# A change to a kernel

A Trainium2 kernel in Tile for eight cores. Each change is traced through the code before it is run; then its result is given, and at the end why.

## The inputs

From the reference program:

~~~python
kernel_name = 'mk_xattn_ffn_d1_seqx_r4_02fcbf'
~~~

The reference program's inputs, by name, type and shape, before any split over the cores:

~~~text
x: bfloat16 [8, 256, 256]
ctx_1024: bfloat16 [8, 77, 256]
L0_xattn_wq: bfloat16 [256, 1024]
L0_xattn_wk: bfloat16 [256, 1024]
L0_xattn_wv: bfloat16 [256, 1024]
L0_xattn_wo: bfloat16 [1024, 256]
L0_xattn_bo: bfloat16 [256]
L0_xattn_w1: bfloat16 [256, 1024]
L0_xattn_b1: bfloat16 [1024]
L0_xattn_w2: bfloat16 [1024, 256]
L0_xattn_b2: bfloat16 [256]
L0_xattn_ln1_g: bfloat16 [256]
L0_xattn_ln1_b: bfloat16 [256]
L0_xattn_ln2_g: bfloat16 [256]
L0_xattn_ln2_b: bfloat16 [256]
L0_ffn_router_weight: bfloat16 [16, 256]
L0_ffn_e_bias: bfloat16 [16]
L0_ffn_gate_w: bfloat16 [16, 128, 256]
L0_ffn_up_w: bfloat16 [16, 128, 256]
L0_ffn_down_w: bfloat16 [16, 256, 128]
L0_ffn_sh_gate_w: bfloat16 [256, 256]
L0_ffn_sh_up_w: bfloat16 [256, 256]
L0_ffn_sh_down_w: bfloat16 [256, 256]
~~~

## The kernel

This version passes the check below.

~~~python
from concourse import mybir
from concourse.libnrt import (
    PhysicalAddress,
    get_dma_mask_from_physical,
    logical_to_physical_core_id,
)
BF = mybir.dt.bfloat16
F32 = mybir.dt.float32
ACT = mybir.ActivationFunctionType
ALU = mybir.AluOpType
AX = mybir.AxisListType
EPS = 1e-5
NK = 77
def input_shard_spec():
    return {
        "x": (("core_a", "core_b", "hbm"), None, None),
        "ctx_1024": (("core_a", "core_b", "hbm"), None, None),
    }
def kernel(tc, ins, outs):
    nc = tc.nc
    out = outs[0]
    full = lambda v: v[tuple(slice(None) for _ in v.shape)]
    x, ctx = full(ins["x"]), full(ins["ctx_1024"])
    W = {k[len("L0_xattn_"):]: full(v) for k, v in ins.items() if k.startswith("L0_xattn_")}
    Fw = {k[len("L0_ffn_"):]: full(v) for k, v in ins.items() if k.startswith("L0_ffn_")}
    with tc.sbuf_pool(name="const", bufs=1) as cp, tc.sbuf_pool(name="work", bufs=1) as wp, \
            tc.sbuf_pool(name="rot", bufs=4) as rp, tc.psum_pool(name="ps", bufs=7) as pp, \
            tc.psum_pool(name="pw", bufs=1) as pw:
        T = range(2)
        v, s, g, pe = nc.vector, nc.scalar, nc.gpsimd, nc.tensor
        Eng = mybir.EngineType
        def ps(shape, dt=F32, name="ps"):
            return pp.tile(shape, dt, name=name, tag="ps")
        def wtile(shape, dt, name):
            return wp.tile(shape, dt, name=name)
        xt = wtile([128, 2, 256], BF, "xt")
        ct = wtile([NK, 256], BF, "ct")
        rows = [cp.tile([4, 128], BF, name=f"rows{i}") for i in T]
        wk, wq, wv, w1 = (wtile([128, 2, 1024], BF, n) for n in ("wk", "wq", "wv", "w1"))
        wo, w2 = (wtile([128, 8, 256], BF, n) for n in ("wo", "w2"))
        wo_heads = W["wo"].rearrange("(i r w d) n -> r w d i n", i=4, r=2, w=2)
        def row(eng, w, dst):
            eng.dma_start(out=dst, in_=w.rearrange("(a p) -> a p", p=128))
        def wload(eng, w, t):
            eng.dma_start(out=t[:], in_=w.rearrange("(a p) n -> p a n", p=128))
        bob, b2b = cp.tile([128, 256], BF, name="bob"), cp.tile([128, 256], BF, name="b2b")
        b1r = cp.tile([128, 128], BF, name="b1r")
        v.memset(b1r[:], 0.0)
        row(g, W["ln1_g"], rows[0][0:2])
        row(g, W["ln1_b"], rows[0][2:4])
        nc.sync.dma_start(out=ct[:], in_=ctx[0])
        s.dma_start(out=xt[:], in_=x[0].rearrange("(p t) d -> p t d", t=2))
        def spread_row(w, dst):
            nc.sync.dma_start(out=dst[:], in_=w.unsqueeze(0).to_broadcast([128, 256]))
        for h in range(2):
            c = slice(h * 512, h * 512 + 512)
            nc.sync.dma_start(out=wk[:, :, c], in_=W["wk"].rearrange("(a p) n -> p a n", p=128)[:, :, c])
        for h in range(2):
            c = slice(h * 512, h * 512 + 512)
            nc.sync.dma_start(out=wq[:, :, c], in_=W["wq"].rearrange("(a p) n -> p a n", p=128)[:, :, c])
        for w, t in (("wv", wv), ("wo", wo), ("w1", w1), ("w2", w2)):
            if w == "wo":
                for r in range(2):
                    for o in range(2):
                        nc.sync.dma_start(out=wo[64 * r:64 * r + 64, o::2, :], in_=wo_heads[r, o])
            else:
                wload(nc.sync, W[w], t)
            if w == "wv":
                spread_row(W["bo"], bob)
            if w == "wo":
                spread_row(W["b2"], b2b)
                row(nc.sync, W["ln2_g"], rows[1][0:2])
                row(nc.sync, W["ln2_b"], rows[1][2:4])
                row(nc.sync, W["b1"], b1r[0:8])
        eb = wtile([128, 16], BF, "eb")
        nc.sync.dma_start(out=eb[:], in_=Fw["e_bias"].unsqueeze(0).to_broadcast([128, 16]))
        gT = wtile([128, 2, 18 * 128], BF, "gT")
        uT = wtile([128, 2, 18 * 128], BF, "uT")
        dT = wtile([128, 18 * 256], BF, "dT")
        rwT = wtile([128, 2, 16], BF, "rwT")
        gw = Fw["gate_w"].rearrange("e i h -> (e i) h")
        uw = Fw["up_w"].rearrange("e i h -> (e i) h")
        nc.sync.dma_start_transpose(out=rwT[:], in_=Fw["router_weight"])
        nc.sync.dma_start_transpose(out=gT[:, :, 2048:], in_=Fw["sh_gate_w"])
        nc.sync.dma_start_transpose(out=uT[:, :, 2048:], in_=Fw["sh_up_w"])
        nc.sync.dma_start_transpose(out=gT[:, :, 0:2048], in_=gw)
        nc.sync.dma_start_transpose(out=uT[:, :, 0:2048], in_=uw)
        nc.sync.dma_start_transpose(out=dT[:, 4096:].rearrange("p (a b) -> p a b", a=2), in_=Fw["sh_down_w"])
        nc.sync.dma_start_transpose(out=dT[:, 0:4096].unsqueeze(1), in_=Fw["down_w"].rearrange("e h i -> (e h) i"))
        sched = tc.manual_schedule(engines={Eng.SP, Eng.PE, Eng.Activation, Eng.Pool, Eng.DVE})
        sched.__enter__()
        ones = cp.tile([128, 128], BF, name="ones")
        v.memset(ones[:], 1.0)
        ident = cp.tile([128, 128], BF, name="ident")
        g.memset(ident[:], 0.0)
        g.affine_select(out=ident[:], in_=ident[:], compare_op=ALU.not_equal, fill=1.0, base=0,
                        pattern=[[-1, 128]], channel_multiplier=1)
        vf1 = cp.tile([128, 4], F32, name="vf1")
        vf2 = cp.tile([128, 4], F32, name="vf2")
        epst = cp.tile([128, 2], F32, name="epst")
        v.memset(epst[:, 0:1], EPS)
        v.memset(epst[:, 1:2], EPS * EPS)
        mt = cp.tile([128, 8, 64], BF, name="mt")
        rn, rnh = cp.tile([128, 2, 16], F32, name="rn"), cp.tile([128, 2, 16], BF, name="rnh")
        sel = cp.tile([128, 8, 16], BF, name="sel")
        v.memset(sel[:], 0.0)
        self_ = sel[:].rearrange("p a b -> p (a b)")
        v.memset(self_[0:64, 0:127:18], 1.0)
        v.memset(self_[64:128, 1:128:18], 1.0)
        bst = cp.tile([128, 4, 9], F32, name="bst")
        g.memset(bst[:], 0.0)
        g.memset(bst[:, :, 8:9], 256 * EPS)
        nhalf = cp.tile([128, 1], F32, name="nhalf")
        g.memset(nhalf[:], -0.5)
        every = [[wtile([128, 4, 256], BF, f"every{t}{i}") for i in range(2)] for t in T]
        for e in every[0] + every[1]:
            g.memset(e[:], 0.0)
        tie = cp.tile([128, 16], F32, name="tie")
        for i in range(16):
            g.memset(tie[:, i:i + 1], -i * 1e-30)
        warm = pw.tile([128, 256], F32, name="warm", tag="w")
        def fill(n):
            for _ in range(n):
                pe.matmul(warm[:, 0:128], ones[:], ones[:], start=True, stop=True)
        def stats(mv, src, npart):
            st = rp.tile([128, 6], F32, name="st")
            v.bn_stats(st[0:npart], src)
            return lambda: v.bn_aggr(mv, st[0:npart])
        def transposed(src, npart, pool=pp, tag="ps"):
            pt = pool.tile([128, 2, 128], BF, name="pt", tag=tag)
            for kt in range(2):
                pe.transpose(pt[:, kt, 0:npart], src[0:npart, kt * 128:(kt + 1) * 128], ident[0:npart, 0:npart])
            return pt
        def columns(dst, r):
            n = dst.shape[1]
            p = ps([128, n], BF)
            pe.transpose(p[:], r[0:n], ident[0:n, 0:n])
            return lambda: v.tensor_copy(dst[:], p[:])
        def affine(dst, pt, vf, n):
            for kt in range(2):
                v.tensor_scalar(dst[:, kt, :], pt[:, kt, 0:n], vf[:, kt:kt + 1], vf[:, 2 + kt:3 + kt],
                                op0=ALU.mult, op1=ALU.add)
        def affine_s(dst, pt, vf, n):
            for kt in range(2):
                s.activation(dst[:, kt, :], pt[:, kt, 0:n], ACT.Identity, scale=vf[:, kt:kt + 1],
                             bias=vf[:, 2 + kt:3 + kt])
        mvc = wtile([128, 2], F32, "mvc")
        mvx = wtile([128, 2, 2], F32, "mvx")
        sdc, rc = wtile([128, 1], F32, "sdc"), wtile([128, 1], F32, "rc")
        sdx, rx = wtile([128, 2, 2], F32, "sdx"), wtile([128, 2, 2], F32, "rx")
        fill(30)
        stats(mvc[0:NK], ct[:], NK)()
        s.activation(sdc[0:NK], mvc[0:NK, 1:2], ACT.Sqrt, bias=epst[0:NK, 0:1])
        a0 = stats(mvx[:, 0, :], xt[:, 0, :], 128)
        v.reciprocal(rc[0:NK], sdc[0:NK])
        a0()
        def qdeviation(t):
            s.activation(sdx[:, 1, t:t + 1], mvx[:, t, 1:2], ACT.Sqrt, bias=epst[:, 1:2], scale=1.0 + EPS)
        qdeviation(0)
        kz = wtile([128, 256], BF, "kz")
        v.tensor_scalar(kz[0:NK], ct[:], mvc[0:NK, 0:1], rc[0:NK], op0=ALU.subtract, op1=ALU.mult)
        a1 = stats(mvx[:, 1, :], xt[:, 1, :], 128)
        knT = wtile([128, 2, NK], BF, "knT")
        qnT = wtile([128, 2, 256], BF, "qnT")
        pq, xq = {}, {}
        columns(vf1, rows[0])()
        v.reciprocal(rx[:, 1, 0:1], sdx[:, 1, 0:1])
        a1()
        pk = [pp.tile([128, 128], BF, name="pk", tag="ps") for _ in T]
        for kt in T:
            pe.transpose(pk[kt][:, 0:NK], kz[0:NK, kt * 128:(kt + 1) * 128], ident[0:NK, 0:NK])
        s.activation(knT[:, 0, :], pk[0][:, 0:NK], ACT.Identity, scale=vf1[:, 0:1], bias=vf1[:, 2:3])
        qdeviation(1)
        fill(4)
        def qnormal(t):
            qz = wtile([128, 256], BF, f"qz{t}")
            v.tensor_scalar(qz[:], xt[:, t, :], mvx[:, t, 0:1], rx[:, 1, t:t + 1], op0=ALU.subtract, op1=ALU.mult)
            pq[t] = [ps([128, 128], BF) for _ in T]
            for kt in T:
                pe.transpose(pq[t][kt][:], qz[:, kt * 128:(kt + 1) * 128], ident[:])
        def qaffine(t):
            c = slice(t * 128, (t + 1) * 128)
            s.activation(qnT[:, 0, c], pq[t][0][:], ACT.Identity, scale=vf1[:, 0:1], bias=vf1[:, 2:3])
            v.tensor_scalar(qnT[:, 1, c], pq[t][1][:], vf1[:, 1:2], vf1[:, 3:4], op0=ALU.mult, op1=ALU.add)
        def xnormal(t):
            xq[t] = wtile([128, 256], F32, f"xq{t}")
            g.tensor_scalar(xq[t][:], xt[:, t, :], mvx[:, t, 0:1], rx[:, 0, t:t + 1], op0=ALU.subtract, op1=ALU.mult)
        def proj(w, h):
            p = ps([128, 512])
            for kt in range(2):
                pe.matmul(p[0:NK, :], knT[:, kt, :], w[:, kt, h * 512:(h + 1) * 512], start=kt == 0, stop=kt == 1)
            return p
        heads = lambda ap: ap.rearrange("p (h d) -> p h d", d=64)
        kss, kr = wtile([128, 16], F32, "kss"), wtile([128, 16], F32, "kr")
        kn, vsb = wtile([128, 16, 64], BF, "kn"), wtile([128, 1024], BF, "vsb")
        ksq = wtile([128, 8, NK], BF, "ksq")
        def ksquare(h):
            p = ps([128, 4, NK])
            for j in range(4):
                m = 4 * h + j
                for kt in range(2):
                    pe.matmul(p[:, j, :], wk[:, kt, m * 128:(m + 1) * 128], knT[:, kt, :], start=kt == 0, stop=kt == 1)
            return lambda: s.activation(ksq[:, 4 * h:4 * h + 4], p[:], ACT.Square)
        qnormal(0)
        v.tensor_scalar(knT[:, 1, :], pk[1][:, 0:NK], vf1[:, 1:2], vf1[:, 3:4], op0=ALU.mult, op1=ALU.add)
        v.reciprocal(rx[:, 1, 1:2], sdx[:, 1, 1:2])
        sq0 = ksquare(0)
        sq1 = ksquare(1)
        qnormal(1)
        qaffine(0)
        s.activation(sdx[:, 0, :], mvx[:, :, 1], ACT.Sqrt, bias=epst[:, 0:1])
        sq0()
        qaffine(1)
        v.reciprocal(rx[:, 0, :], sdx[:, 0, :])
        sq1()
        xnormal(0)
        xnormal(1)
        xqb = [wtile([128, 256], BF, f"xqb{t}") for t in T]
        xtb = [wtile([128, 256], F32, f"xtb{t}") for t in T]
        qsb, qsq, qn = (wtile([128, 8, 256], BF, n) for n in ("qsb", "qsq", "qn"))
        def qproj(t, i, copy=s.copy):
            p = ps([128, 4, 128])
            for j in range(4):
                m = i * 4 + j
                for kt in range(2):
                    pe.matmul(p[:, j, :], wq[:, kt, m * 128:(m + 1) * 128], qnT[:, kt, t * 128:(t + 1) * 128],
                              start=kt == 0, stop=kt == 1)
            copy(qsb[:, 4 * i:4 * i + 4, t * 128:(t + 1) * 128], p[:])
        def qsquare(eng, t, i):
            c = (slice(None), slice(4 * i, 4 * i + 4), slice(t * 128, (t + 1) * 128))
            eng.tensor_mul(qsq[c], qsb[c], qsb[c])
        def kscale(h):
            v.scalar_tensor_tensor(kn[0:NK, h * 8:h * 8 + 8],
                                   kr[0:NK, h * 8:h * 8 + 8].unsqueeze(2).to_broadcast([NK, 8, 64]), 1e12,
                                   heads(pk[h][0:NK]), op0=ALU.min, op1=ALU.mult)
        def vproj(h):
            p = proj(wv, h)
            s.copy(vsb[0:NK, h * 512:(h + 1) * 512], p[0:NK])
        res = {}
        def residual(t):
            res[t] = ps([128, 256], name=f"res{t}")
            pe.matmul(res[t][:], ident[:], xqb[t][:], start=True, stop=False)
        knf = kn[:].rearrange("p h d -> p (h d)")
        def mtile(h, copy):
            mp = ps([128, 4, 64])
            for j in range(4):
                for r in T:
                    hd_ = 8 * h + 4 * (j // 2) + 2 * r + j % 2
                    c = slice(hd_ * 64, hd_ * 64 + 64)
                    pe.matmul(mp[64 * r:64 * r + 64, j, :], vsb[0:NK, c], knf[0:NK, c], start=True, stop=True,
                              tile_position=(0, 64 * r))
            return lambda: copy(mt[:, 4 * h:4 * h + 4, :], mp[:])
        pk = {0: proj(wk, 0)}
        qproj(0, 0, v.tensor_copy)
        qsquare(v, 0, 0)
        qproj(0, 1)
        kp = ps([128, 16])
        for m in range(8):
            pe.matmul(kp[0:NK, :], ksq[:, m, :], sel[:, m, :], start=m == 0, stop=m == 7)
        s.activation(kss[0:NK], kp[0:NK], ACT.Sqrt)
        v.reciprocal(kr[0:NK], kss[0:NK])
        qproj(1, 0)
        kscale(0)
        qsquare(v, 0, 1)
        qsquare(g, 1, 0)
        qproj(1, 1)
        pk[1] = proj(wk, 1)
        kscale(1)
        vproj(0)
        qsquare(v, 1, 1)
        vproj(1)
        for t in T:
            g.tensor_add(xqb[t][:], xq[t][:], bob[:])
        sp = {}
        def qsum(t):
            sp[t] = ps([128, 16])
            for m in range(8):
                pe.matmul(sp[t][:], qsq[:, m, t * 128:(t + 1) * 128], sel[:, m, :], start=m == 0, stop=m == 7)
        def qroot(t):
            s.activation(rn[:, t, :], sp[t][:], ACT.Sqrt)
        wf = wtile([128, 8, 256], BF, "wf")
        def wfold(h):
            fp = [ps([128, 2, 256], name=f"fp{r}") for r in T]
            for i in T:
                for w in T:
                    for r in T:
                        o = 4 * h + 2 * i + w
                        k = slice(64 * r, 64 * r + 64)
                        pe.matmul(fp[r][64 * w:64 * w + 64, i, :], mt[k, o, :], wo[k, o, :], start=True, stop=True,
                                  tile_position=(64 * r, 64 * w))
            return [lambda copy, r=r: copy(wf[:, 4 * h + r:4 * h + 4:2, :], fp[r][:]) for r in T]
        def qscale(t, i):
            p = ps([128, 4, 128], BF)
            for j in range(4):
                m = i * 4 + j
                for w in T:
                    h = 2 * m + w
                    pe.transpose(p[64 * w:64 * w + 64, j, :], rnh[:, t, h:h + 1].to_broadcast([128, 64]), ident[:],
                                 tile_position=(0, 64 * w))
            c = (slice(None), slice(4 * i, 4 * i + 4), slice(t * 128, (t + 1) * 128))
            return lambda: v.tensor_mul(qn[c], p[:], qsb[c])
        def attn(t, ms=(0, 2, 1, 3, 4, 6, 5, 7)):
            for m in ms:
                pe.matmul(res[t][:], qn[:, m, t * 128:(t + 1) * 128], wf[:, m, :], start=False, stop=m == 7)
        def ln_stats(i, src, pool, between=lambda: None):
            mv = rp.tile([128, 2], F32, name="mv")
            v.bn_stats(bst[:, i, 0:6], src)
            between()
            v.bn_aggr(mv[:], bst[:, i])
            ri = rp.tile([128, 1], F32, name="ri")
            if pool:
                g.tensor_tensor(ri[:], mv[:, 1:2], nhalf[:], op=ALU.pow)
            else:
                s.activation(ri[:], mv[:, 1:2], ACT.Sqrt)
            return mv, ri
        def ln_apply(src, name, mv, ri, *where, late=False):
            z = wtile([128, 256], BF, name)
            v.tensor_scalar(z[:], src[:], mv[:, 0:1], ri[:], op0=ALU.subtract, op1=ALU.mult)
            return z if late else transposed(z, 128, *where)
        def ln_center(src, name, mv):
            c = wtile([128, 256], BF, name)
            v.tensor_scalar_sub(c[:], src[:], mv[:, 0:1])
            return c
        def ln_scale(ri, name):
            d = wtile([128, 128], BF, name)
            v.tensor_scalar_mul(d[:], ident[:], ri[:])
            return d
        def turned(c, d, pool, tag):
            p = pool.tile([128, 2, 128], F32, name="pt", tag=tag)
            for kt in range(2):
                pe.matmul(p[:, kt, :], c[:, kt * 128:(kt + 1) * 128], d[:], start=True, stop=True)
            return p
        def mlp_norm(t, kt, eng, p):
            xnT[t] = xnT.get(t) or wtile([128, 2, 128], BF, f"xnT{t}")
            if eng is s:
                s.activation(xnT[t][:, kt, :], p, ACT.Identity, scale=vf2[:, kt:kt + 1], bias=vf2[:, 2 + kt:3 + kt])
            else:
                v.tensor_scalar(xnT[t][:, kt, :], p, vf2[:, kt:kt + 1], vf2[:, 2 + kt:3 + kt],
                                op0=ALU.mult, op1=ALU.add)
        hp = {}
        def mlp_bias(t, i):
            hp[t, i] = ps([128, 4, 128])
            pe.matmul(hp[t, i][:], b1r[:], ident[:, 4 * i:4 * i + 4].unsqueeze(2).to_broadcast([128, 4, 128]),
                      start=True, stop=False)
        def mlp_in(t, i, n=1):
            p = hp[t, i]
            for kt in range(2):
                for j in range(4):
                    m = 4 * i + j
                    pe.matmul(p[:, j, :], w1[:, kt, m * 128:(m + 1) * 128], xnT[t][:, kt, :],
                              start=False, stop=kt == 1 and j == 3)
            w = 4 // n
            for c in range(0, 4, w):
                s.activation(hT[t][:, 4 * i + c:4 * i + c + w], p[:, c:c + w], ACT.Gelu)
        rb, x1, po = {}, {}, {}
        def mlp_skip(t):
            rb[t] = wtile([128, 256], BF, f"rb{t}")
            v.tensor_add(rb[t][:], res[t][:], xtb[t][:])
        def mlp_out(t, ms=range(8)):
            po[t] = po.get(t) or ps([128, 256])
            for m in ms:
                pe.matmul(po[t][:], hT[t][:, m, :], w2[:, m, :], start=m == 0, stop=False)
        def mlp_base(t):
            pe.matmul(po[t][:], ident[:], rb[t][:], start=False, stop=True)
        def mlp_keep(t):
            x1[t] = wtile([128, 256], F32, f"x1{t}")
            s.copy(x1[t][:], po[t][:])
        def moe_hidden(t, pt, copy):
            hd = wtile([128, 2, 128], BF, f"hd{t}")
            copy(hd[:], pt[:])
            return hd
        def logits(t):
            for kt in range(2):
                pe.matmul(lp[:, t, :], hd[t][:, kt, :], rwT[:, kt, :], start=kt == 0, stop=kt == 1)
        eb2 = cp.tile([128, 16], F32, name="eb2")
        cw = [wtile([128, 16], BF, f"cw{t}") for t in T]
        def route(t):
            f = lambda shape, n: wtile(shape, F32, f"{n}{t}")
            sg, sc, key, wr = (f([128, 16], n) for n in ("sg", "sc", "key", "wr"))
            su, mx = f([128, 4, 2], "su"), f([128, 4, 2], "mx")
            g1, g2, cmp = f([128, 4], "g1"), f([128, 4], "g2"), f([128, 4, 4], "cmp")
            top, ws = f([128, 8], "top"), f([128, 1], "ws")
            s.activation(sg[:], lp[:, t, :], ACT.Tanh, scale=0.5)
            yield
            v.tensor_add(sc[:], sg[:], eb2[:])
            yield
            s4 = sc[:].rearrange("p (g a b) -> p g a b", a=2, b=2)
            v.tensor_tensor(su[:], s4[:, :, :, 0], s4[:, :, :, 1], op=ALU.add)
            v.tensor_tensor(mx[:], s4[:, :, :, 0], s4[:, :, :, 1], op=ALU.max)
            yield
            v.tensor_tensor(g2[:], su[:, :, 0], su[:, :, 1], op=ALU.max)
            v.tensor_tensor(g1[:], mx[:, :, 0], mx[:, :, 1], op=ALU.add)
            yield
            v.tensor_tensor(g1[:], g1[:], g2[:], op=ALU.max)
            v.tensor_scalar_add(sg[:], sg[:], 1.0)
            yield
            v.tensor_tensor(cmp[:], g1[:].unsqueeze(1).to_broadcast([128, 4, 4]),
                            g1[:].unsqueeze(2).to_broadcast([128, 4, 4]), op=ALU.is_gt)
            yield
            v.tensor_reduce(g2[:], cmp[:], axis=AX.X, op=ALU.add)
            yield
            v.scalar_tensor_tensor(key[:].rearrange("p (g a) -> p g a", a=4),
                                   g2[:].unsqueeze(2).to_broadcast([128, 4, 4]), 1.5,
                                   sc[:].rearrange("p (g a) -> p g a", a=4), op0=ALU.is_lt, op1=ALU.mult)
            yield
            v.tensor_add(key[:], key[:], tie[:])
            yield
            v.max(top[:], key[:])
            yield
            v.scalar_tensor_tensor(wr[:], key[:], top[:, 3:4], sg[:], op0=ALU.is_ge, op1=ALU.mult, accum_out=ws[:])
            yield
            v.tensor_scalar(ws[:], ws[:], 2e-20, None, op0=ALU.add)
            yield
            v.reciprocal(ws[:], ws[:])
            yield
            v.tensor_scalar(cw[t][:], wr[:], ws[:], 2.5, op0=ALU.mult, op1=ALU.mult)
        def adv(*rs, n=1):
            for _ in range(n):
                for r in rs:
                    next(r, None)
        hu = [wtile([128, 18, 128], BF, f"hu{t}") for t in T]
        hw = [wtile([128, 16, 128], BF, f"hw{t}") for t in T]
        yo = [wtile([128, 256], BF, f"yo{t}") for t in T]
        def moe_in(t, qd, eng=None, between=lambda: None, after=lambda: None):
            es = [16, 17] if qd == 4 else range(qd * 4, qd * 4 + 4)
            n = len(es)
            gp, up = ps([128, 4, 128]), ps([128, 4, 128])
            for p, wt in ((gp, gT), (up, uT)):
                for j, e in enumerate(es):
                    for kt in range(2):
                        pe.matmul(p[:, j, :], wt[:, kt, e * 128:(e + 1) * 128], hd[t][:, kt, :],
                                  start=kt == 0, stop=kt == 1)
                if p is gp:
                    between()
            sl = rp.tile([128, 4, 128], BF, name="sl", bufs=6)
            s.activation(sl[:, 0:n], gp[:, 0:n], ACT.Silu)
            dst = hu[t][:, es[0]:es[0] + n]
            after()
            if eng:
                us = rp.tile([128, 4, 128], BF, name="us")
                s.copy(us[:, 0:n], up[:, 0:n])
                return lambda: eng.tensor_mul(dst, us[:, 0:n], sl[:, 0:n])
            return lambda: v.tensor_mul(dst, up[:, 0:n], sl[:, 0:n])
        def moe_out(t, steps, n=1):
            w = 256 // n
            y = [ps([128, w], name=f"y{t}{c}") for c in range(n)]
            for es in steps:
                for c in range(n):
                    for e in es:
                        src = hu if e >= 16 else hw
                        pe.matmul(y[c][:], src[t][:, e, :], dT[:, e * 256 + c * w:e * 256 + (c + 1) * w],
                                  start=e == steps[0][0], stop=e == steps[-1][-1])
            def add():
                for c in range(n):
                    o = slice(c * w, (c + 1) * w)
                    v.tensor_add(yo[t][:, o], y[c][:], x1[t][:, o])
            return add
        qsum(0)
        ma = mtile(0, s.copy)
        qsum(1)
        residual(0)
        qroot(0)
        ma()
        qroot(1)
        v.reciprocal(rn[:, 0, :], rn[:, 0, :])
        v.tensor_scalar_min(rnh[:, 0, :], rn[:, 0, :], 1e12)
        v.reciprocal(rn[:, 1, :], rn[:, 1, :])
        v.tensor_scalar_min(rnh[:, 1, :], rn[:, 1, :], 1e12)
        mtile(1, s.copy)()
        wa = wfold(0)
        wa[0](s.copy)
        for t in T:
            g.tensor_add(xtb[t][:], xt[:, t, :], b2b[:])
        wa[1](v.tensor_copy)
        qscale(0, 0)()
        qscale(0, 1)()
        wa = wfold(1)
        wa[0](s.copy)
        wa[1](s.copy)
        qscale(1, 0)()
        cf = columns(vf2, rows[1])
        dummy = wtile([128, 2], F32, "dummy")
        st, pt, hd, xnT = {}, {}, {}, {}
        hT = [wtile([128, 8, 128], BF, f"hT{t}") for t in T]
        attn(0)
        qm = qscale(1, 1)
        st[0] = ln_stats(0, res[0][:], True, cf)
        s.activation(dummy[:, 0:1], epst[:, 0:1], ACT.Gelu)
        qm()
        cz = ln_center(res[0], "z20", st[0][0])
        residual(1)
        attn(1, (0, 2, 1, 3))
        mlp_bias(0, 0)
        mlp_bias(0, 1)
        attn(1, (4, 6, 5, 7))
        mlp_bias(1, 0)
        dg = ln_scale(st[0][1], "d20")
        half = [ps([128, 128]), pw.tile([128, 128], F32, name="half", tag="w")]
        for kt in range(2):
            pe.matmul(half[kt][:], cz[:, kt * 128:(kt + 1) * 128], dg[:], start=True, stop=True)
        mlp_norm(0, 1, s, half[1][:])
        mlp_norm(0, 0, v, half[0][:])
        st[1] = ln_stats(1, res[1][:], True)
        mlp_skip(0)
        cz = ln_center(res[1], "z21", st[1][0])
        mlp_in(0, 0, 2)
        mlp_in(0, 1)
        mlp_bias(1, 1)
        dg = ln_scale(st[1][1], "d21")
        mlp_skip(1)
        mlp_out(0, range(4))
        pt[1] = turned(cz, dg, pw, "w")
        for kt in range(2):
            mlp_norm(1, kt, v, pt[1][:, kt, :])
        mlp_out(0, range(4, 8))
        mlp_base(0)
        mlp_in(1, 0, 2)
        mlp_in(1, 1)
        s.activation(dummy[:, 1:2], epst[:, 0:1], ACT.Silu)
        st[0] = ln_stats(2, po[0][:], True)
        cz = ln_center(po[0], "z30", st[0][0])
        v.tensor_scalar(eb2[:], eb[:], 2.0, 1.0, op0=ALU.mult, op1=ALU.add)
        mlp_out(1, range(4))
        dg = ln_scale(st[0][1], "d30")
        pt[0] = turned(cz, dg, pp, "ps")
        mlp_out(1, range(4, 8))
        mlp_base(1)
        hd[0] = moe_hidden(0, pt[0], v.tensor_copy)
        st[1] = ln_stats(3, po[1][:], True)
        lp = pw.tile([128, 2, 16], F32, name="lp", tag="w")
        logits(0)
        r0, r1 = route(0), route(1)
        adv(r0)
        m04 = moe_in(0, 4)
        mlp_keep(0)
        adv(r0, n=3)
        cz = ln_center(po[1], "z31", st[1][0])
        adv(r0)
        dg = ln_scale(st[1][1], "d31")
        adv(r0)
        m00 = moe_in(0, 0, eng=g)
        m00()
        adv(r0, n=1)
        def hidden1():
            hd[1] = moe_hidden(1, turned(cz, dg, pp, "ps"), s.copy)
        m01 = moe_in(0, 1, eng=g, between=hidden1, after=lambda: (logits(1), adv(r1)))
        m01()
        adv(r0, n=3)
        m02 = moe_in(0, 2, eng=g)
        mlp_keep(1)
        m02()
        bs = [wtile([128, 16, 128], BF, f"bs{t}") for t in T]
        cwd = [[nc.dram_tensor(f"cw_rows{t}{h}", [8, 128], BF) for h in range(2)] for t in T]
        def put(t, h):
            nc.sync.dma_start(out=full(cwd[t][h]).rearrange("e t -> t e"), in_=cw[t][:, 8 * h:8 * h + 8])
        def spread(t, h):
            nc.sync.dma_start(out=bs[t][:, 8 * h:8 * h + 8],
                              in_=full(cwd[t][h]).unsqueeze(0).to_broadcast([128, 8, 128]))
        def weigh(t, qd, eng=v):
            e = slice(4 * qd, 4 * qd + 4)
            eng.tensor_mul(hw[t][:, e], hu[t][:, e], bs[t][:, e])
        adv(r0, r1, n=6)
        put(0, 0)
        put(0, 1)
        m03 = moe_in(0, 3, eng=g)
        m03()
        adv(r1, n=20)
        m10 = moe_in(1, 0)
        put(1, 0)
        spread(0, 0)
        put(1, 1)
        spread(0, 1)
        spread(1, 0)
        spread(1, 1)
        m04()
        m10()
        m11 = moe_in(1, 1, eng=g)
        m11()
        m12 = moe_in(1, 2, eng=g)
        m12()
        m13 = moe_in(1, 3, eng=v)
        m14 = moe_in(1, 4, eng=v)
        weigh(0, 0)
        weigh(0, 1)
        m13()
        weigh(0, 2)
        weigh(0, 3)
        m14()
        ov = out.rearrange("b (p t) d -> t p b d", t=2)
        coll = tc.collective(replica_groups=[list(range(8))], shared_outs=[e[:] for e in every[0] + every[1]], sems=4)
        cc = coll.__enter__()
        def gather(t):
            near, far = cc.sems[2 * t], cc.sems[2 * t + 1]
            parts = ((near, slice(1, 4)), (far, slice(4, 8)))
            nc.sync.dma_start(out=ov[t][:, 0], in_=yo[t][:])
            for arm in tc.SwitchCoreId([Eng.Pool], n=128):
                rank = arm.logical % 8
                phys = [logical_to_physical_core_id(arm.logical - rank + r, arm.node_id_4, trn_type="TRN2")
                        for r in range(8)]
                masks = [get_dma_mask_from_physical(p, phys[0]) for p in phys]
                root = PhysicalAddress.from_phys(phys[0])
                if rank > 0:
                    cc.remote_dma(every[t][rank // 4][:, rank % 4, :], yo[t][:], remote_sem=(near, far)[rank // 4],
                                  pid=root.pnc, routing_id=root.rid, dma_engine_mask=masks[rank])
                else:
                    if t == 0:
                        cc.wait_entry_barrier(synchronizes=[e[:] for e in every[0] + every[1]])
                    for i, (sem, r) in enumerate(parts):
                        cc.wait_inc(sem, sum(m.bit_count() for m in masks[r]), acquire=[every[t][i][:]])
            for i, (sem, r) in enumerate(parts):
                nc.sync.dma_start(out=ov[t][:, r], in_=every[t][i][:, r.start % 4:4])
        y0 = moe_out(0, [[16, 17, *range(16)]])
        weigh(1, 0)
        weigh(1, 1)
        y0()
        gather(0)
        weigh(1, 2)
        weigh(1, 3)
        moe_out(1, [[16, 17, *range(8)], range(8, 16)], 2)()
        gather(1)
        coll.__exit__(None, None, None)
        sched.__exit__(None, None, None)
~~~

## The check

Each version is built for the chip and then run in the instruction-level simulator with its race detector on. The run must end, and the outputs must be finite and agree with the reference within bounds. A version can fail by a data race, a semaphore race, a deadlock, NaN or inf, wrong values, a read of memory that it has not written, or a refusal by the build. The simulator fills memory that was never written with NaN and refuses most reads of bytes that still belong to an earlier tile. Tile gives a tile its slot at its first write; tiles of one tag take their slots in the order in which the code first writes them, while other ready work may be reordered; a deadlock over slots is found when the kernel is built.

## Change 1, to the kernel above

~~~diff
--- before.py
+++ after.py
@@ -71,7 +71,10 @@
                 spread_row(W["b2"], b2b)
                 row(nc.sync, W["ln2_g"], rows[1][0:2])
                 row(nc.sync, W["ln2_b"], rows[1][2:4])
-                row(nc.sync, W["b1"], b1r[0:8])
+                b1_rows = W["b1"].rearrange("(i j p) -> i j p", i=2, p=128)
+                for i in range(2):
+                    nc.sync.dma_start(out=b1r[:].rearrange("(a b p) n -> b a p n", a=2, p=32)[i][:, 0:4],
+                                      in_=b1_rows[i].unsqueeze(0).to_broadcast([2, 4, 128]))
         eb = wtile([128, 16], BF, "eb")
         nc.sync.dma_start(out=eb[:], in_=Fw["e_bias"].unsqueeze(0).to_broadcast([128, 16]))
         gT = wtile([128, 2, 18 * 128], BF, "gT")
@@ -238,8 +241,7 @@
             s.copy(vsb[0:NK, h * 512:(h + 1) * 512], p[0:NK])
         res = {}
         def residual(t):
-            res[t] = ps([128, 256], name=f"res{t}")
-            pe.matmul(res[t][:], ident[:], xqb[t][:], start=True, stop=False)
+            pe.matmul(res[t][:], ident[:], xqb[t][:], start=False, stop=False)
         knf = kn[:].rearrange("p h d -> p (h d)")
         def mtile(h, copy):
             mp = ps([128, 4, 64])
@@ -299,9 +301,10 @@
                                  tile_position=(0, 64 * w))
             c = (slice(None), slice(4 * i, 4 * i + 4), slice(t * 128, (t + 1) * 128))
             return lambda: v.tensor_mul(qn[c], p[:], qsb[c])
-        def attn(t, ms=(0, 2, 1, 3, 4, 6, 5, 7)):
+        def attn(t, ms):
+            res[t] = res.get(t) or ps([128, 256], name=f"res{t}")
             for m in ms:
-                pe.matmul(res[t][:], qn[:, m, t * 128:(t + 1) * 128], wf[:, m, :], start=False, stop=m == 7)
+                pe.matmul(res[t][:], qn[:, m, t * 128:(t + 1) * 128], wf[:, m, :], start=m == 0, stop=m == 7)
         def ln_stats(i, src, pool, between=lambda: None):
             mv = rp.tile([128, 2], F32, name="mv")
             v.bn_stats(bst[:, i, 0:6], src)
@@ -338,10 +341,13 @@
                 v.tensor_scalar(xnT[t][:, kt, :], p, vf2[:, kt:kt + 1], vf2[:, 2 + kt:3 + kt],
                                 op0=ALU.mult, op1=ALU.add)
         hp = {}
-        def mlp_bias(t, i):
-            hp[t, i] = ps([128, 4, 128])
-            pe.matmul(hp[t, i][:], b1r[:], ident[:, 4 * i:4 * i + 4].unsqueeze(2).to_broadcast([128, 4, 128]),
-                      start=True, stop=False)
+        def mlp_bias():
+            for q in range(4):
+                k = slice(32 * q, 32 * q + 32)
+                hp[q // 2, q % 2] = pw.tile([128, 4, 128], F32, name="hp", tag="w") if q == 3 else ps([128, 4, 128])
+                pe.matmul(hp[q // 2, q % 2][:], b1r[k],
+                          ident[k, 32 * q:32 * q + 4].unsqueeze(2).to_broadcast([32, 4, 128]),
+                          start=True, stop=False, tile_position=(32 * q, 0))
         def mlp_in(t, i, n=1):
             p = hp[t, i]
             for kt in range(2):
@@ -458,7 +464,6 @@
         qsum(0)
         ma = mtile(0, s.copy)
         qsum(1)
-        residual(0)
         qroot(0)
         ma()
         qroot(1)
@@ -471,45 +476,42 @@
         wa[0](s.copy)
         for t in T:
             g.tensor_add(xtb[t][:], xt[:, t, :], b2b[:])
-        wa[1](v.tensor_copy)
+        wa[1](s.copy)
         qscale(0, 0)()
         qscale(0, 1)()
         wa = wfold(1)
         wa[0](s.copy)
-        wa[1](s.copy)
-        qscale(1, 0)()
-        cf = columns(vf2, rows[1])
+        wa[1](v.tensor_copy)
         dummy = wtile([128, 2], F32, "dummy")
         st, pt, hd, xnT = {}, {}, {}, {}
         hT = [wtile([128, 8, 128], BF, f"hT{t}") for t in T]
-        attn(0)
-        qm = qscale(1, 1)
+        attn(0, (0, 2, 1, 3))
+        residual(0)
+        cf = columns(vf2, rows[1])
+        attn(0, (4, 6, 5, 7))
         st[0] = ln_stats(0, res[0][:], True, cf)
         s.activation(dummy[:, 0:1], epst[:, 0:1], ACT.Gelu)
-        qm()
+        qm = [qscale(1, 0), qscale(1, 1)]
+        qm[0]()
         cz = ln_center(res[0], "z20", st[0][0])
+        mlp_bias()
+        attn(1, (0, 2, 1, 3))
+        dg = ln_scale(st[0][1], "d20")
+        half = turned(cz, dg, pp, "ps")
+        qm[1]()
         residual(1)
-        attn(1, (0, 2, 1, 3))
-        mlp_bias(0, 0)
-        mlp_bias(0, 1)
         attn(1, (4, 6, 5, 7))
-        mlp_bias(1, 0)
-        dg = ln_scale(st[0][1], "d20")
-        half = [ps([128, 128]), pw.tile([128, 128], F32, name="half", tag="w")]
-        for kt in range(2):
-            pe.matmul(half[kt][:], cz[:, kt * 128:(kt + 1) * 128], dg[:], start=True, stop=True)
-        mlp_norm(0, 1, s, half[1][:])
-        mlp_norm(0, 0, v, half[0][:])
+        mlp_norm(0, 0, v, half[:, 0, :])
+        mlp_norm(0, 1, s, half[:, 1, :])
         st[1] = ln_stats(1, res[1][:], True)
         mlp_skip(0)
         cz = ln_center(res[1], "z21", st[1][0])
         mlp_in(0, 0, 2)
         mlp_in(0, 1)
-        mlp_bias(1, 1)
         dg = ln_scale(st[1][1], "d21")
         mlp_skip(1)
         mlp_out(0, range(4))
-        pt[1] = turned(cz, dg, pw, "w")
+        pt[1] = turned(cz, dg, pp, "ps")
         for kt in range(2):
             mlp_norm(1, kt, v, pt[1][:, kt, :])
         mlp_out(0, range(4, 8))
~~~

### Trace

1. The hunks in diff order.
 - b1 load: one DMA into `b1r[0:8]` becomes two DMAs on the sync queue into a split-partition view of `b1r`.
 - `residual`: loses its tile creation and uses `start=False`.
 - `attn`: creates `res[t]` (tag `ps`) and starts the group at `m == 0`.
 - `mlp_bias`: four K=32 matmuls at `tile_position=(32 * q, 0)`; three `hp` tiles in `ps`, the fourth in `pw` tag `w`.
 - Main sequence: `residual(0)` moves, the `wf` copies swap engines, and `qscale(1, 0)`, `cf` and `mlp_bias` are reordered. `half` and `pt[1]` become `ps` tiles from `turned`.

2. Accumulation into `res`. `attn(0, (0, 2, 1, 3))` issues m=0 first with `start=True` over all 128x256, so bits are cleared and set. m=2, 1, 3 add, then `residual(0)` adds `ident.T @ xqb`, then 4, 6, 5, 7 add, with `stop` at 7. Each term enters once. The transpose of `columns(vf2, ...)` lies between them but owns another tile, hence another bank. For t=1, m=0 also comes first and `residual(1)` comes before 4, 6, 5, 7. `xqb` is written by the Pool adds much earlier. The first `ln_stats` read follows m=7 in both cases. The sums are right.

3. Readiness of `qn` and `wf`. `attn(0, ...)` m=0..3 needs `wf` 0..3, written by two scalar copies (`4*0+r:4:2`), and m=4..7 needs the second `wfold`, copied by scalar and by `v.tensor_copy`. Both engines may read PSUM and write bf16 to SBUF. `attn(1, (0, 2, 1, 3))` needs `qn[:, 0:4]` of t=1, produced by `qm[0]()`; m=4..7 needs `qm[1]()`, which stands before them. On vector the order is bn_stats, `cf`, bn_aggr, `qm[0]`, center, `ln_scale`, `qm[1]`. The tensor queue puts both `qscale(1, .)` and the first half of `attn(1)` before `turned`, and nothing in that list waits for `attn(1, (4, ...))`. No cycle.

4. Does tag `ps` run out of its 7 slots? First writes after the second `wfold`: res0, cf, q10, q11, hp00, hp01, hp10, res1, half.
 - By hp10, the older `fp` tiles are released by their copies, and the live set is at most res0, cf, q10, q11, hp00, hp01, hp10, which is 7.
 - res1 needs one release: cf, whose vector copy precedes and needs only res0's statistics, or q10 through `qm[0]()`.
 - half needs the other of those two. The live set then is res0, q11, hp00, hp01, hp10, res1, half: exactly 7.
 - po0 is next. By then q11 was freed by `qm[1]`, hp00 and hp01 by Gelu, half by the two `mlp_norm` reads, and res0 by `mlp_skip(0)`.
 - pt[1] follows with spare slots.
 Slots come from a free pool: in the old order res0 already stayed live across more than seven later `ps` tiles, so strict rotation is not the rule. It fits with none to spare.

5. Tag `w` has one slot. `warm` was last written by `fill(4)`. hp11 takes the slot and is last read by the Gelu in `mlp_in(1, 1)`. `lp` is first written by `logits(0)`, later on the tensor queue, and that Gelu depends on nothing after it. `half` and `pt[1]` no longer use the tag. This closes.

6. Two readers of `half`. `mlp_norm(0, 0, v, half[:, 0, :])` and `mlp_norm(0, 1, s, half[:, 1, :])` read one bank from two engines; the old code had two banks. The Trainium skill's PSUM page says such simultaneous reads collide. Tile, however, orders any same-bank pair of two engines within a tensor, so scalar waits for vector. `turned` issues two `start=True` groups into disjoint columns; the second clears bits, not data, and neither group adds afterwards. No collision remains.

7. `mlp_bias` arithmetic. q=0: partitions 0..31, `ident[0:32, 0:4]`. q=1: 32..63 with columns 32..35. q=3: 96..127 with columns 96..99. Output column block j receives row 32q+j of `b1r`, so those rows must hold b1 row 4*(q%2)+j, and the other 28 rows are zeroed by `v.memset(b1r[:], 0.0)`. Row tiles at 0/32/64/96 are legal positions and match the operands' start partitions. Each of these four row tiles has its own bank, which is enough to keep them apart. Later `mlp_in` matmuls add with `start=False` onto set bits. The arithmetic is right provided the rows hold what they should.

8. Who writes those rows? The destination is `b1r[:].rearrange("(a b p) n -> b a p n", a=2, p=32)[i][:, 0:4]`, with b=2. After `[i]` the dims are a (2), p (4), n (128), at flat partition 64a+32i+p. For i=0 the intended partitions are 0..3 and 64..67; for i=1, 32..35 and 96..99. The source `b1_rows[i]` is [4, 128] broadcast to [2, 4, 128]: rows 0..3 for i=0, 4..7 for i=1. Since q=2a+i, the intended contents agree with step 7, and the shapes agree.

9. Is that destination addressed as intended? Its pattern is [64 rows, 2], [1 row, 4], [1, 128]: the second dim steps a whole partition and is not the leading one. The Trainium skill's page on DMA states that for an SBUF-side DMA the partition comes from dim 0 only and later steps run inside that partition's row; such a pattern builds, runs and puts data in unrelated SBUF bytes. The exemption there is for a destination walked through a DGE shape register, and no printed line sets one up. Every other SBUF destination in the kernel takes its partitions from one leading slice: `row` writes `[a, p]`, and `wo[64 * r:64 * r + 64, ...]` is split by hand over r.

10. Consequence with numbers. For i=0, a=0: p=0 lands at partition 0, correctly. p=1 lands 128 elements (256 bytes) further in partition 0, beyond the 256-byte row of `b1r`; p=2 and p=3 lie further still. The same happens at partitions 64, 32 and 96. Rows 1..3 of each quadrant of `b1r` then keep the memset zero, so hidden blocks m=1, 2, 3, 5, 6, 7 lose their bias, and 768 bytes in whatever follows `b1r` at four partitions are overwritten. The rows are finite, so the result is a finite error before Gelu, carried into both token tiles. If the simulator instead walks the flat index, the rows come out as in step 8 and nothing else stands against the version.

11. Weighing. Slots, accumulation groups, bank sharing and queue order all close. The remaining fault is the split-partition DMA destination, met first at the b1 load. By the stated rule it gives missing bias values on every schedule; a refusal by the build is less likely, since the rule says such a pattern builds. The forecast is wrong values, with real weight on a pass should the simulator follow the flat pattern.

Verdict before the run: it gives wrong values (chance of passing: 45 in 100).

### Result

The version read memory that it had not written, or went out of bounds.

~~~text
concourse.bass_interp.WorkerFailure: Worker process crashed during simulation: 1 (exit code 1), 2 (exit code 1), 3 (exit code 1), 4 (exit code 1), 5 (exit code 1), 6 (exit code 1), 7 (exit code 1), 8 (exit code 1)
Worker 1 raised ValueError: b1r_121: access pattern [[8192, 2], [1, 512]] at element offset 0, with 2-byte elements, spans bytes [0, 1024) of each partition, counted from the tensor's first byte there, but the tensor's bytes there are [0, 256). On trn2 a run past the end does not wrap into the next partition: it lands on whatever is allocated after the tensor in the same one. Keep the access inside the tensor, or allocate one tensor that covers the whole range
(The other workers' errors are in this exception's `raised`, and on stderr.)
~~~

## Trying a fix

Steps 9 and 10 found this. `[[8192, 2], [1, 512]]` is their pattern for `i == 0`: 64 rows of 128 elements, then four 128-element rows merged, hence bytes `[0, 1024)` against `[0, 256)`. The `i == 1` load repeats it; each quadrant needs its own leading partition slice.

~~~diff
--- before.py
+++ after.py
@@ -73,7 +73,6 @@
                 row(nc.sync, W["ln2_b"], rows[1][2:4])
                 b1_rows = W["b1"].rearrange("(i j p) -> i j p", i=2, p=128)
-                for i in range(2):
-                    nc.sync.dma_start(out=b1r[:].rearrange("(a b p) n -> b a p n", a=2, p=32)[i][:, 0:4],
-                                      in_=b1_rows[i].unsqueeze(0).to_broadcast([2, 4, 128]))
+                for q in range(4):
+                    nc.sync.dma_start(out=b1r[32 * q:32 * q + 4], in_=b1_rows[q % 2])
         eb = wtile([128, 16], BF, "eb")
         nc.sync.dma_start(out=eb[:], in_=Fw["e_bias"].unsqueeze(0).to_broadcast([128, 16]))
~~~

Four loads now each write four rows of 256 bytes from partition `32 * q`, so none runs past `b1r`, and `q % 2` selects the half of `b1` that `hp[q // 2, q % 2]` needs. Two more DMAs are the only addition. The main risk is a fault that the crash hid: the row-tiled bias matmuls had not run before it. A pass is likely. Chance of passing: 84 in 100.

The patched version passed the check.

The run confirms that the four loads stay inside `b1r` and that the bias matmuls which follow give values within the bounds; the patched version was not run on a chip. The patch cures the fault. It keeps the row-tiled `mlp_bias` and everything else of the change, and gives up only the form of two DMAs, which become four. The other SBUF destinations of DMAs in the code take their partitions from a leading slice, so no second place needs mending.

## Why change 1 failed

The deciding rule is in the message and in the Trainium skill's DMA page: only dim 0 of an SBUF-side pattern picks partitions, and later steps stay in the partition that it names, even past the end of the tile's row. Before the change, `row(nc.sync, W["b1"], b1r[0:8])` took its partitions from one leading slice. The fault is not only the simulator's: by that page, measured on trn2, such a pattern builds, runs and reaches unrelated SBUF bytes.

The trace in hindsight. Steps 9 and 10 found the cause, and their count of 768 bytes past the tile is right.

The wrong turn is the classification in steps 10 and 11. Step 10 went on to "a finite error before Gelu", which does not follow even for a chip, since it did not trace what the overwritten bytes at each of four partitions held; and it allowed only a flat walk as the simulator's alternative. Step 11 then ranked "wrong values" first. The simulator refuses an access past a tile's own bytes when it meets it, an outcome that the result groups with reads of unwritten memory. The trace had already counted bytes outside `b1r`, so out of bounds was the outcome to rank first, before any value is compared.

Step 10's bias loss is the chip consequence by that rule, not run here. The trace named no second fault, and the patched version, which keeps the lines of its slot and bank steps, passed.

To carry over. When a change reads or writes an SBUF tile by DMA through a rearranged partition axis, keep partitions in dim 0 only (a destination walked through a DGE shape register is exempt) and compare the bytes of the later dims with the tile's row; a run past that row is an out-of-bounds access before it is a wrong value.
